# A change to a kernel

A Trainium2 kernel in Tile for eight cores. Each change is traced through the code before it is run; then its result is given, and at the end why.

## The inputs

From the reference program:

~~~python
kernel_name = 'mk_metaformer_d1_conv_nhwc256_r2_303303'
~~~

The reference program's inputs, by name, type and shape, before any split over the cores:

~~~text
x: bfloat16 [1, 64, 128, 128]
L0_conv_ln_w: bfloat16 [64, 128, 128]
L0_conv_ln_b: bfloat16 [64, 128, 128]
L0_conv_wq: bfloat16 [128, 64]
L0_conv_wk: bfloat16 [128, 64]
L0_conv_wv: bfloat16 [128, 64]
L0_conv_wb: bfloat16 [4, 64]
L0_conv_wg_w: bfloat16 [128, 64]
L0_conv_wg_b: bfloat16 [128]
L0_conv_wrep_w: bfloat16 [64, 128]
L0_conv_wrep_b: bfloat16 [64]
L0_ffn_Wg: bfloat16 [128, 8]
L0_ffn_bg: bfloat16 [8]
L0_ffn_W1: bfloat16 [8, 128, 512]
L0_ffn_b1: bfloat16 [8, 512]
L0_ffn_W2: bfloat16 [8, 512, 128]
L0_ffn_b2: bfloat16 [8, 128]
~~~

## The kernel

This version passes the check below. Lines that stand in the diff are not repeated here, as marked.

~~~python
# ... lines 1 to 3 stand in the diff
from concourse.masks import make_identity
F32 = mybir.dt.float32
BF16 = mybir.dt.bfloat16
AF = mybir.ActivationFunctionType
# ... lines 8 to 13 stand in the diff
        "x": (None, None, every, None),
        "L0_conv_ln_w": (None, every, None),
        "L0_conv_ln_b": (None, every, None),
    }
# ... lines 18 to 168 stand in the diff
            inc = cc.remote_dma_broadcast_einops(Ball[:], bmsg[:], remote_sem=cc.sems[1], repeat="R p f -> S (R p) f")
# ... lines 170 to 328 stand in the diff
~~~

## The check

Each version is built for the chip and then run in the instruction-level simulator with its race detector on. The run must end, and the outputs must be finite and agree with the reference within bounds. A version can fail by a data race, a semaphore race, a deadlock, NaN or inf, wrong values, a read of memory that it has not written, or a refusal by the build. The simulator fills memory that was never written with NaN and refuses most reads of bytes that still belong to an earlier tile. Tile gives a tile its slot at its first write; tiles of one tag take their slots in the order in which the code first writes them, while other ready work may be reordered; a deadlock over slots is found when the kernel is built.

## Change 1, to the kernel above

~~~diff
--- before.py
+++ after.py
@@ -1,3 +1,4 @@
+from contextlib import ExitStack
 import concourse.bass as bass
 import concourse.tile as tile
 from concourse import mybir
@@ -8,6 +9,7 @@
 ALU = mybir.AluOpType
 AX = mybir.AxisListType
 GROUPS = [list(range(8))]
+PSUM = bass.MemoryType.PSUM
 def input_shard_spec():
     every = ("core_a", "core_b", "hbm")
     return {
@@ -18,151 +20,147 @@
 def kernel(tc, ins, outs):
     nc = tc.nc
     out = outs[0]
-    x = ins["x"]
     V, S, T, G = nc.vector, nc.scalar, nc.tensor, nc.gpsimd
-    from contextlib import ExitStack
+    def w(name):
+        return ins["L0_" + name]
     with ExitStack() as es:
         const = es.enter_context(tc.tile_pool(name="const", bufs=1))
-        work = es.enter_context(tc.tile_pool(name="work", bufs=3))
-        ps_s = es.enter_context(tc.tile_pool(name="ps_s", bufs=6, space=bass.MemoryType.PSUM))
-        ps_o = es.enter_context(tc.tile_pool(name="ps_o", bufs=2, space=bass.MemoryType.PSUM))
+        work = es.enter_context(tc.tile_pool(name="work", bufs=2))
+        psA = es.enter_context(tc.tile_pool(name="psA", bufs=2, space=PSUM))
+        psB = es.enter_context(tc.tile_pool(name="psB", bufs=4, space=PSUM))
+        def bankA(shape, dt, name):
+            return psA.tile(shape, dt, name=name, tag="a")
+        def bankB(shape, dt, name):
+            return psB.tile(shape, dt, name=name, tag="b")
         S.preload_act_table_set("natural_log_exp_and_others")
         xs = const.tile([128, 8, 128], BF16, name="xs")
         lw = const.tile([128, 8, 128], BF16, name="lw")
         lb = const.tile([128, 8, 128], BF16, name="lb")
-        for ih in range(2):
-            p = slice(64 * ih, 64 * ih + 64)
-            i = slice(8 * ih, 8 * ih + 8)
-            (nc.sync, nc.scalar)[ih].dma_start(out=xs[p], in_=x[0, :, i, :])
-        for ih in range(2):
-            p = slice(64 * ih, 64 * ih + 64)
-            i = slice(8 * ih, 8 * ih + 8)
-            (nc.sync, nc.scalar)[ih].dma_start(out=lw[p], in_=ins["L0_conv_ln_w"][:, i, :])
-            (nc.sync, nc.scalar)[ih].dma_start(out=lb[p], in_=ins["L0_conv_ln_b"][:, i, :])
-        wqkvg = const.tile([128, 4, 2, 64], BF16, name="wqkvg")
-        for n, k in enumerate(("wq", "wk", "wv", "wg_w")):
-            nc.gpsimd.dma_start(out=wqkvg[:, n, 0, :], in_=ins["L0_conv_" + k][:, :])
+        for dst, src in ((xs, ins["x"][0]), (lw, w("conv_ln_w")), (lb, w("conv_ln_b"))):
+            for ih in range(2):
+                (nc.sync, nc.scalar)[ih].dma_start(out=dst[64 * ih:64 * ih + 64], in_=src[:, 8 * ih:8 * ih + 8, :])
+        wn = const.tile([128, 4, 2, 64], BF16, name="wn")
         wb_n = const.tile([4, 2, 64], BF16, name="wb_n")
-        nc.gpsimd.dma_start(out=wb_n[:, 0, :], in_=ins["L0_conv_wb"][:, :])
         wrep_n = const.tile([64, 128], BF16, name="wrep_n")
-        nc.gpsimd.dma_start(out=wrep_n[:], in_=ins["L0_conv_wrep_w"][:, :])
-        gb16 = const.tile([128, 1], BF16, name="gb16")
-        nc.gpsimd.dma_start(out=gb16[:], in_=ins["L0_conv_wg_b"][:].unsqueeze(1))
+        gbr = const.tile([128, 128], BF16, name="gbr")
         rb16 = const.tile([128, 1], BF16, name="rb16")
-        for ih in range(2):
-            nc.gpsimd.dma_start(out=rb16[64 * ih:64 * ih + 64], in_=ins["L0_conv_wrep_b"][:].unsqueeze(1))
+        b1n = const.tile([32, 128], BF16, name="b1n")
+        b2 = const.tile([8, 128], BF16, name="b2")
+        Wg = const.tile([128, 8], BF16, name="Wg")
+        bg = const.tile([1, 8], BF16, name="bg")
         W1 = const.tile([128, 8, 512], BF16, name="W1")
-        nc.sync.dma_start(out=W1[:], in_=ins["L0_ffn_W1"][:, :, :].rearrange("e d h -> d e h"))
         W2 = const.tile([128, 8, 4, 128], BF16, name="W2")
-        nc.sync.dma_start(out=W2[:], in_=ins["L0_ffn_W2"][:, :, :].rearrange("e (c p) d -> p e c d", p=128))
-        b1n = const.tile([32, 128], BF16, name="b1n")
-        nc.gpsimd.dma_start(out=b1n[:], in_=ins["L0_ffn_b1"][:, :].rearrange("e (c p) -> (e c) p", p=128))
-        b2 = const.tile([8, 128], BF16, name="b2")
-        nc.gpsimd.dma_start(out=b2[:], in_=ins["L0_ffn_b2"][:, :])
-        Wg = const.tile([128, 8], BF16, name="Wg")
-        nc.gpsimd.dma_start(out=Wg[:], in_=ins["L0_ffn_Wg"][:, :])
-        bg = const.tile([1, 8], BF16, name="bg")
-        nc.gpsimd.dma_start(out=bg[:], in_=ins["L0_ffn_bg"][:].unsqueeze(0))
         ident = const.tile([128, 128], BF16, name="ident")
         make_identity(nc, ident[:])
+        V.memset(gbr[:], 0.0)
+        for n, k in enumerate(("wv", "wg_w", "wq", "wk")):
+            G.dma_start(out=wn[:, n, 0, :], in_=w("conv_" + k)[:, :])
+        G.dma_start(out=wb_n[:, 0, :], in_=w("conv_wb")[:, :])
+        for ih in range(2):
+            nc.sync.dma_start(out=gbr[64 * ih:64 * ih + 1, :], in_=w("conv_wg_b")[:].unsqueeze(0))
+        for ih in range(2):
+            nc.sync.dma_start(out=rb16[64 * ih:64 * ih + 64], in_=w("conv_wrep_b")[:].unsqueeze(1))
+        nc.sync.dma_start(out=wrep_n[:], in_=w("conv_wrep_w")[:, :])
+        nc.sync.dma_start(out=Wg[:], in_=w("ffn_Wg")[:, :])
+        nc.sync.dma_start(out=bg[:], in_=w("ffn_bg")[:].unsqueeze(0))
+        nc.sync.dma_start(out=b1n[:], in_=w("ffn_b1")[:, :].rearrange("e (c p) -> (e c) p", p=128))
+        nc.sync.dma_start(out=b2[:], in_=w("ffn_b2")[:, :])
+        for e in range(0, 8, 2):
+            nc.sync.dma_start(out=W1[:, e:e + 2], in_=w("ffn_W1")[e:e + 2].rearrange("e d h -> d e h"))
+            nc.sync.dma_start(out=W2[:, e:e + 2], in_=w("ffn_W2")[e:e + 2].rearrange("e (c p) d -> p e c d", p=128))
         ones = const.tile([128, 128], BF16, name="ones")
         V.memset(ones[:], 1.0)
         onesf = const.tile([128, 128], F32, name="onesf")
         V.memset(onesf[:], 1.0)
-        onesr = const.tile([1, 128], BF16, name="onesr")
-        V.memset(onesr[:], 1.0)
+        VT = const.tile([128, 16, 4, 33], BF16, name="VT")
+        G.memset(VT[:], 1.0)
+        nms = []
+        for n in range(4):
+            nm = const.tile([128, 4, 32], BF16, name=f"nm{n}")
+            G.memset(nm[:], 0.0)
+            nms.append(nm)
         sel4 = const.tile([128, 4], BF16, name="sel4")
         V.tensor_add(sel4[:], ident[:, 0:4], ident[:, 32:36])
         V.tensor_add(sel4[:], sel4[:], ident[:, 64:68])
         V.tensor_add(sel4[:], sel4[:], ident[:, 96:100])
         sel = const.tile([128, 4, 128], BF16, name="sel")
         V.tensor_copy(sel[:], sel4[:].unsqueeze(2).broadcast_to([128, 4, 128]))
-        V.tensor_copy(wqkvg[:, :, 1, :], wqkvg[:, :, 0, :])
-        V.tensor_copy(wb_n[:, 1, :], wb_n[:, 0, :])
-        wT = const.tile([128, 4, 128], BF16, name="wT")
-        pT = ps_s.tile([128, 4, 128], BF16, name="pT", tag="s")
-        for n in range(4):
-            T.transpose(pT[:, n, :], wqkvg[:, n, :, :].rearrange("o t c -> o (t c)"), ident[:])
-        V.tensor_copy(wT[:], pT[:])
-        wvb = const.tile([128, 132], BF16, name="wvb")
-        V.tensor_copy(wvb[:, 0:128], wT[:, 2, :])
-        pB = ps_s.tile([128, 4], BF16, name="pB", tag="s")
-        T.transpose(pB[:], wb_n[:].rearrange("o t c -> o (t c)"), ident[0:4, 0:4])
-        V.tensor_copy(wvb[:, 128:132], pB[:])
-        wrepT = const.tile([128, 64], BF16, name="wrepT")
-        wrep_p = const.tile([64, 4, 32], BF16, name="wrep_p")
-        V.tensor_copy(wrep_p[:], wrep_n[:].rearrange("o (c h) -> o h c", h=4))
-        pW = ps_s.tile([128, 64], BF16, name="pW", tag="s")
-        T.transpose(pW[:], wrep_p[:].rearrange("o h c -> o (h c)"), ident[0:64, 0:64])
-        V.tensor_copy(wrepT[:], pW[:])
-        pb1 = ps_s.tile([128, 32], BF16, name="pb1", tag="s")
-        T.transpose(pb1[:], b1n[:], ident[0:32, 0:32])
-        b1T = const.tile([128, 32], F32, name="b1T")
-        V.tensor_copy(b1T[:], pb1[:])
-        ngb = const.tile([128, 1], F32, name="ngb")
-        V.tensor_scalar_mul(ngb[:], gb16[:], -1.0)
-        rb = const.tile([128, 1], F32, name="rb")
-        V.tensor_copy(rb[:], rb16[:])
         def stats(src, eps, name):
-            st = work.tile([128, 8, 6], F32, name=name + "st", tag=name + "st")
-            for il in range(src.shape[1]):
+            n = src.shape[1]
+            st = work.tile([128, n, 6], F32, name=name + "st")
+            for il in range(n):
                 V.bn_stats(out=st[:, il, :], in_=src[:, il, :])
-            n = src.shape[1]
-            mu = work.tile([128, 8], F32, name=name + "mu", tag=name + "mu")[:, :n]
-            var = work.tile([128, 8], F32, name=name + "var", tag=name + "var")[:, :n]
-            rs = work.tile([128, 8], F32, name=name + "rs", tag=name + "rs")[:, :n]
-            df = work.tile([128, 8], F32, name=name + "df", tag=name + "df")[:, :n]
-            V.tensor_add(mu, st[:, :n, 1], st[:, :n, 4])
-            V.tensor_scalar_mul(mu, mu, 0.5)
-            V.tensor_sub(df, st[:, :n, 1], st[:, :n, 4])
-            V.tensor_mul(df, df, df)
-            V.tensor_add(var, st[:, :n, 2], st[:, :n, 5])
-            V.tensor_scalar_mul(df, df, 0.25)
-            V.scalar_tensor_tensor(out=var, in0=var, scalar=1.0 / 128, in1=df, op0=ALU.mult, op1=ALU.add)
-            V.tensor_scalar_add(rs, var, eps)
-            S.activation(rs, rs, AF.Ln)
-            S.activation(rs, rs, AF.Exp, scale=-0.5)
+            mu = work.tile([128, n], F32, name=name + "mu")
+            var = work.tile([128, n], F32, name=name + "var")
+            rs = work.tile([128, n], F32, name=name + "rs")
+            df = work.tile([128, n], F32, name=name + "df")
+            V.tensor_sub(df[:], st[:, :, 1], st[:, :, 4])
+            V.tensor_add(var[:], st[:, :, 2], st[:, :, 5])
+            V.scalar_tensor_tensor(out=df[:], in0=df[:], scalar=32.0, in1=df[:], op0=ALU.mult, op1=ALU.mult)
+            V.tensor_add(mu[:], st[:, :, 1], st[:, :, 4])
+            V.tensor_add(var[:], var[:], df[:])
+            V.tensor_scalar(out=var[:], in0=var[:], scalar1=1.0 / 128, scalar2=eps, op0=ALU.mult, op1=ALU.add)
+            V.tensor_scalar_mul(mu[:], mu[:], 0.5)
+            S.activation(rs[:], var[:], AF.Ln)
+            S.activation(rs[:], rs[:], AF.Exp, scale=-0.5)
             return mu, var, rs
         mu, var, rs = stats(xs, 1e-6, "c")
-        yw = const.tile([128, 8, 128], BF16, name="yw")
-        for il in range(8):
-            V.tensor_scalar(out=yw[:, il, :], in0=xs[:, il, :], scalar1=mu[:, il:il + 1], scalar2=rs[:, il:il + 1],
-                            op0=ALU.subtract, op1=ALU.mult)
         y2 = work.tile([128, 8], F32, name="y2")
-        V.tensor_mul(y2[:], rs, rs)
-        V.tensor_mul(y2[:], y2[:], var)
+        V.tensor_scalar_add(var[:], var[:], -1e-6)
+        V.tensor_mul(y2[:], rs[:], rs[:])
+        y2b = work.tile([128, 8], F32, name="y2b")
         y2s = work.tile([128, 1], F32, name="y2s")
-        V.reduce_sum(y2s[:], y2[:], axis=AX.X)
-        V.tensor_mul(yw[:], yw[:], lw[:])
-        pv = ps_s.tile([16, 1], F32, name="pv", tag="s")
+        V.scalar_tensor_tensor(out=y2b[:], in0=y2[:], scalar=1.0, in1=var[:], op0=ALU.mult, op1=ALU.mult, accum_out=y2s[:])
+        pv = bankB([16, 1], F32, "pv")
         T.matmul(pv[:], lhsT=onesf[:, 0:16], rhs=y2s[:], start=True, stop=True)
         vmsg = work.tile([16, 1], F32, name="vmsg")
         V.tensor_copy(vmsg[:], pv[:])
         vall = work.tile([128, 1], F32, name="vall")
         bmsg = const.tile([16, 512], BF16, name="bmsg")
         Ball = const.tile([128, 512], BF16, name="Ball")
-        VT = const.tile([128, 16, 128], BF16, name="VT")
+        yw = const.tile([128, 8, 128], BF16, name="yw")
+        nmr = work.tile([128, 8], F32, name="nmr")
+        V.scalar_tensor_tensor(out=nmr[:], in0=mu[:], scalar=-1.0, in1=rs[:], op0=ALU.mult, op1=ALU.mult)
+        for il in range(8):
+            if il % 3 == 2:
+                S.activation(yw[:, il, :], xs[:, il, :], AF.Identity, scale=rs[:, il:il + 1], bias=nmr[:, il:il + 1])
+            else:
+                V.tensor_scalar(out=yw[:, il, :], in0=xs[:, il, :], scalar1=mu[:, il:il + 1],
+                                scalar2=rs[:, il:il + 1], op0=ALU.subtract, op1=ALU.mult)
+        for ic in range(2):
+            V.tensor_mul(yw[:, 4 * ic:4 * ic + 4], yw[:, 4 * ic:4 * ic + 4], lw[:, 4 * ic:4 * ic + 4])
+        G.tensor_copy(wn[:, :, 1, :], wn[:, :, 0, :])
+        G.tensor_copy(wb_n[:, 1, :], wb_n[:, 0, :])
+        wT = const.tile([128, 4, 128], BF16, name="wT")
+        pT = bankB([128, 4, 128], BF16, "pT")
+        for n in range(4):
+            T.transpose(pT[:, n, :], wn[:, n, :, :].rearrange("o t c -> o (t c)"), ident[:])
+        S.copy(wT[:], pT[:])
+        wbT = const.tile([128, 4], BF16, name="wbT")
+        pB = bankB([128, 4], BF16, "pB")
+        T.transpose(pB[:], wb_n[:].rearrange("o t c -> o (t c)"), ident[0:4, 0:4])
+        S.copy(wbT[:], pB[:])
+        xn = const.tile([128, 8, 128], BF16, name="xn")
         BT = const.tile([128, 4, 16], BF16, name="BT")
+        rg = const.tile([128, 1], F32, name="rg")
         with tc.collective(replica_groups=GROUPS, shared_outs=[vall[:], Ball[:]], sems=2) as cc:
             inc = cc.remote_dma_broadcast_einops(vall[:], vmsg[:], remote_sem=cc.sems[0], repeat="R p f -> S (R p) f")
             cc.wait_inc(cc.sems[0], inc, acquire=[vall[:]])
-            pg = ps_s.tile([128, 1], F32, name="pg", tag="s")
+            pg = bankB([128, 1], F32, "pg")
             T.matmul(pg[:], lhsT=onesf[:], rhs=vall[:], start=True, stop=True)
-            rg = const.tile([128, 1], F32, name="rg")
             V.tensor_scalar(out=rg[:], in0=pg[:], scalar1=1.0 / (16 * 8192), scalar2=1e-5, op0=ALU.mult, op1=ALU.add)
             S.activation(rg[:], rg[:], AF.Ln)
-            S.activation(rg[:], rg[:], AF.Exp, scale=-0.5)
-            xn = const.tile([128, 8, 128], BF16, name="xn")
-            V.scalar_tensor_tensor(out=xn[:], in0=yw[:], scalar=rg[:], in1=lb[:], op0=ALU.mult, op1=ALU.add)
-            for q in range(8):
-                pvt = ps_s.tile([128, 2, 132], F32, name="pvt", tag="s")
-                for t in range(2):
-                    ih, il = divmod(2 * q + t, 8)
+            last_ln = S.activation(rg[:], rg[:], AF.Exp, scale=-0.5)
+            for ic in range(2):
+                sl = slice(4 * ic, 4 * ic + 4)
+                V.scalar_tensor_tensor(out=xn[:, sl], in0=yw[:, sl], scalar=rg[:], in1=lb[:, sl], op0=ALU.mult, op1=ALU.add)
+            pbt0 = bankB([128, 16, 4], F32, "pbt0")
+            for il in range(8):
+                for ih in range(2):
                     p = slice(64 * ih, 64 * ih + 64)
-                    T.matmul(pvt[:, t, :], lhsT=xn[p, il, :], rhs=wvb[p, :], start=True, stop=True)
-                S.copy(VT[:, 2 * q:2 * q + 2, :], pvt[:, :, 0:128])
-                V.tensor_copy(BT[:, :, 2 * q:2 * q + 2].rearrange("p h i -> p i h"), pvt[:, :, 128:132])
-            pbm = ps_s.tile([16, 512], BF16, name="pbm", tag="s")
+                    T.matmul(pbt0[:, 8 * ih + il, :], lhsT=xn[p, il, :], rhs=wbT[p, :], start=True, stop=True)
+            V.tensor_copy(BT[:], pbt0[:].rearrange("p i h -> p h i"))
+            pbm = bankB([16, 512], BF16, "pbm")
             for h in range(4):
                 T.transpose(pbm[:, 128 * h:128 * h + 128], BT[:, h, :], ident[:])
             V.tensor_copy(bmsg[:], pbm[:])
@@ -170,159 +168,208 @@
             cc.wait_inc(cc.sems[1], inc, acquire=[Ball[:]])
         Q = const.tile([128, 16, 128], BF16, name="Q")
         K = const.tile([128, 16, 128], BF16, name="K")
-        U = const.tile([128, 16, 128], BF16, name="U")
-        for c in range(4):
+        th = const.tile([128, 16, 128], BF16, name="th")
+        for c in (0, 2, 1, 3):
             ih, ic = divmod(c, 2)
             p = slice(64 * ih, 64 * ih + 64)
+            sl = slice(4 * c, 4 * c + 4)
             rhs = xn[p, 4 * ic:4 * ic + 4, :].rearrange("p a b -> p (a b)")
-            for n, dst in ((0, Q), (1, K), (3, U)):
-                pp = ps_s.tile([128, 512], F32, name="pp", tag="s")
-                T.matmul(pp[:], lhsT=wT[p, n, :], rhs=rhs, start=True, stop=True)
-                d = dst[:, 4 * c:4 * c + 4, :].rearrange("p a b -> p (a b)")
-                if n == 0:
-                    S.activation(d, pp[:], AF.Copy, scale=float(32 ** -0.5))
-                elif n == 1:
-                    V.tensor_copy(d, pp[:])
-                else:
-                    S.activation(d, pp[:], AF.Exp, scale=-1.0, bias=ngb[:])
-        pbt = ps_s.tile([128, 512], BF16, name="pbt", tag="s")
+            pq = bankB([128, 512], F32, "pq")
+            T.matmul(pq[:], lhsT=wT[p, 2, :], rhs=rhs, start=True, stop=True)
+            S.activation(Q[:, sl, :].rearrange("p a b -> p (a b)"), pq[:], AF.Copy, scale=float(32 ** -0.5))
+            pk = bankB([128, 512], F32, "pk")
+            T.matmul(pk[:], lhsT=wT[p, 3, :], rhs=rhs, start=True, stop=True)
+            V.tensor_copy(K[:, sl, :].rearrange("p a b -> p (a b)"), pk[:])
+        for c in (0, 2, 1, 3):
+            ih, ic = divmod(c, 2)
+            p = slice(64 * ih, 64 * ih + 64)
+            pvg = bankA([128, 2, 2, 256], F32, "pvg")
+            for a in range(2):
+                T.matmul(pvg[:, a, :, 128:256], lhsT=ones[p, :], rhs=gbr[p, :].unsqueeze(1).broadcast_to([64, 2, 128]),
+                         start=True, stop=False, skip_group_check=True)
+                for b in range(2):
+                    T.matmul(pvg[:, a, b, :], lhsT=xn[p, 4 * ic + 2 * a + b, :],
+                             rhs=wT[p, 0:2, :].rearrange("p a b -> p (a b)"), start=False, stop=(b == 1),
+                             skip_group_check=True)
+            V.tensor_copy(VT[:, 4 * c:4 * c + 4, :, 0:32],
+                          pvg[:, :, :, 0:128].rearrange("p a b (h c) -> p (a b) h c", h=4))
+            S.activation(th[:, 4 * c:4 * c + 4, :].rearrange("p (a b) c -> p a b c", a=2), pvg[:, :, :, 128:256],
+                         AF.Tanh, scale=0.5)
+            V.tensor_scalar_add(th[:, 4 * c:4 * c + 4, :], th[:, 4 * c:4 * c + 4, :], 1.0)
+        S.preload_act_table_set("natural_log_exp_and_others")
+        wrepT = const.tile([128, 64], BF16, name="wrepT")
+        wrep_p = const.tile([64, 4, 32], BF16, name="wrep_p")
+        G.tensor_copy(wrep_p[:], wrep_n[:].rearrange("o (c h) -> o h c", h=4))
+        pW = bankB([128, 64], BF16, "pW")
+        T.transpose(pW[:], wrep_p[:].rearrange("o h c -> o (h c)"), ident[0:64, 0:64])
+        S.mul(wrepT[:], pW[:], 0.5)
+        pb1 = bankB([128, 32], BF16, "pb1")
+        T.transpose(pb1[:], b1n[:], ident[0:32, 0:32])
+        b1T = const.tile([128, 32], F32, name="b1T")
+        S.copy(b1T[:], pb1[:])
+        rb = const.tile([128, 1], F32, name="rb")
+        G.tensor_copy(rb[:], rb16[:])
+        bg4 = const.tile([1, 4, 8], BF16, name="bg4")
+        G.tensor_copy(bg4[:], bg[:].unsqueeze(1).broadcast_to([1, 4, 8]))
+        pbt = bankB([128, 512], BF16, "pbt")
         for h in range(4):
             T.transpose(pbt[:, 128 * h:128 * h + 128], Ball[:, 128 * h:128 * h + 128], ident[:])
         BTall = const.tile([128, 512], BF16, name="BTall")
-        V.tensor_copy(BTall[:], pbt[:])
+        S.copy(BTall[:], pbt[:])
         t_all = const.tile([128, 8, 128], F32, name="t_all")
-        oT = {}
         def bias_rhs(b, h):
             return b[:, 128 * h:128 * h + 128].unsqueeze(1).broadcast_to([128, 4, 128])
-        for g in (0, 2, 1, 3):
-            nm = work.tile([128, 4, 32], BF16, name="nm")
-            G.memset(nm[:], 0.0)
-            sps = [ps_s.tile([128, 4, 128], F32, name="s1", tag="s") for h in range(4)]
+        def s1(g):
+            sp = [bankA([128, 2, 4, 128], F32, "s1") for _ in range(2)]
             for a in range(4):
-                i = 4 * g + a
                 for h in range(4):
                     hp = slice(32 * h, 32 * h + 32)
-                    T.matmul(sps[h][:, a, :], lhsT=Q[hp, i, :], rhs=K[hp, i, :], start=(a == 0), stop=False,
-                             tile_position=(32 * h, 0), skip_group_check=True)
+                    T.matmul(sp[h // 2][:, h % 2, a, :], lhsT=Q[hp, 4 * g + a, :], rhs=K[hp, 4 * g + a, :],
+                             start=(a == 0), stop=False, tile_position=(32 * h, 0), skip_group_check=True)
             for h in range(4):
-                T.matmul(sps[h][:], lhsT=ident[:], rhs=bias_rhs(Ball, h), start=False, stop=True, skip_group_check=True)
-            for h in range(4):
-                V.tensor_reduce(out=nm[:, h, 0:4], in_=sps[h][:], axis=AX.X, op=ALU.max, negate=True)
-            pm = ps_o.tile([128, 128], BF16, name="pm", tag="o")
+                T.matmul(sp[h // 2][:, h % 2], lhsT=ident[:], rhs=bias_rhs(Ball, h), start=False, stop=True,
+                         skip_group_check=True)
+            return sp
+        order = (0, 2, 1, 3)
+        sp = s1(order[0])
+        oT = {}
+        last_exp = None
+        lnst = {}
+        for n, g in enumerate(order):
+            nm = nms[n]
+            for hh in range(2):
+                V.tensor_reduce(out=nm[:, 2 * hh:2 * hh + 2, 0:4], in_=sp[hh][:], axis=AX.X, op=ALU.max, negate=True)
+            if n + 1 < 4:
+                sp = s1(order[n + 1])
+            pm = bankB([128, 128], BF16, "pm")
             T.transpose(pm[:], nm[:].rearrange("p h i -> p (h i)"), ident[:])
             nmT = work.tile([128, 128], BF16, name="nmT")
             V.tensor_copy(nmT[:], pm[:])
-            sps = [ps_s.tile([128, 4, 128], F32, name="s2", tag="s") for h in range(4)]
-            for a in range(4):
-                i = 4 * g + a
-                for h in range(4):
-                    hp = slice(32 * h, 32 * h + 32)
-                    T.matmul(sps[h][:, a, :], lhsT=K[hp, i, :], rhs=Q[hp, i, :], start=(a == 0), stop=False,
-                             tile_position=(32 * h, 0), skip_group_check=True)
-            for h in range(4):
-                T.matmul(sps[h][:], lhsT=ident[:], rhs=bias_rhs(BTall, h), start=False, stop=False, skip_group_check=True)
+            s2 = [bankB([128, 4, 128], F32, "s2") for h in range(4)]
             for a in range(4):
                 for h in range(4):
                     hp = slice(32 * h, 32 * h + 32)
-                    T.matmul(sps[h][:, a, :], lhsT=sel[hp, a, :], rhs=nmT[hp, :], start=False, stop=True,
+                    T.matmul(s2[h][:, a, :], lhsT=K[hp, 4 * g + a, :], rhs=Q[hp, 4 * g + a, :], start=(a == 0),
+                             stop=False, tile_position=(32 * h, 0), skip_group_check=True)
+            for h in range(4):
+                T.matmul(s2[h][:], lhsT=ident[:], rhs=bias_rhs(BTall, h), start=False, stop=False, skip_group_check=True)
+            for a in range(4):
+                for h in range(4):
+                    hp = slice(32 * h, 32 * h + 32)
+                    T.matmul(s2[h][:, a, :], lhsT=sel[hp, a, :], rhs=nmT[hp, :], start=False, stop=True,
                              tile_position=(32 * h, 0), skip_group_check=True)
             PT = work.tile([128, 4, 4, 128], BF16, name="PT")
             for h in range(4):
-                S.activation(PT[:, h], sps[h][:], AF.Exp)
-            po = ps_o.tile([128, 4, 128], F32, name="po", tag="o")
-            pz = ps_o.tile([128, 4, 128], F32, name="pz", tag="o")
-            for h in range(4):
-                hp = slice(32 * h, 32 * h + 32)
-                T.matmul(pz[hp, :, :], lhsT=ones[:, 0:32], rhs=PT[:, h], start=True, stop=True,
-                         tile_position=(0, 32 * h))
+                last_exp = S.activation(PT[:, h], s2[h][:], AF.Exp)
+            o = work.tile([128, 4, 4, 32], BF16, name="o")
+            for b in range(2):
+                po = bankB([128, 2, 4, 33], F32, "po")
+                for a in range(2):
+                    for h in range(4):
+                        T.matmul(po[:, a, h, :], lhsT=PT[:, h, 2 * b + a, :], rhs=VT[:, 4 * g + 2 * b + a, h, :],
+                                 start=True, stop=True)
+                rz = work.tile([128, 2, 4], F32, name="rz")
+                V.reciprocal(rz[:], po[:, :, :, 32])
+                gz = work.tile([128, 8, 32], F32, name="gz")
+                G.tensor_tensor(out=gz[:], in0=th[:, 4 * g + 2 * b:4 * g + 2 * b + 2, :].rearrange("p a (h c) -> p (a h) c", h=4),
+                                in1=rz[:].rearrange("p a h -> p (a h)").unsqueeze(2).broadcast_to([128, 8, 32]), op=ALU.mult)
+                V.tensor_tensor(out=o[:, 2 * b:2 * b + 2].rearrange("p a h c -> p (a h) c"),
+                                in0=po[:, :, :, 0:32].rearrange("p a h c -> p (a h) c"), in1=gz[:], op=ALU.mult)
+            pt = bankB([128, 4, 128], BF16, "pt")
             for a in range(4):
-                for h in range(4):
-                    hp = slice(32 * h, 32 * h + 32)
-                    T.matmul(po[hp, a, :], lhsT=VT[:, 4 * g + a, hp], rhs=PT[:, h, a, :], start=True, stop=True,
-                             tile_position=(0, 32 * h))
-            d = work.tile([128, 4, 128], F32, name="d")
-            V.scalar_tensor_tensor(out=d[:], in0=U[:, 4 * g:4 * g + 4, :], scalar=1.0, in1=pz[:], op0=ALU.add, op1=ALU.mult)
-            V.reciprocal(d[:], d[:])
-            o = work.tile([128, 4, 128], BF16, name="o", bufs=4)
-            V.tensor_mul(o[:], po[:], d[:])
-            oT[g] = o
+                T.transpose(pt[:, a, :], o[:, a].rearrange("p h c -> p (h c)"), ident[:])
+            ot = work.tile([128, 4, 128], BF16, name="ot", bufs=3)
+            S.copy(ot[:], pt[:])
+            oT[g] = ot
             if g >= 2:
                 ic = g - 2
-                pr = ps_o.tile([128, 4, 128], F32, name="pr", tag="o")
+                pr = bankB([128, 4, 128], F32, "pr")
                 for ih in range(2):
-                    p = slice(64 * ih, 64 * ih + 64)
-                    T.matmul(pr[p], lhsT=wrepT[:], rhs=oT[2 * ih + ic][:], start=True, stop=True,
+                    T.matmul(pr[64 * ih:64 * ih + 64], lhsT=wrepT[:], rhs=oT[2 * ih + ic][:], start=True, stop=True,
                              tile_position=(0, 64 * ih))
                 V.scalar_tensor_tensor(out=t_all[:, 4 * ic:4 * ic + 4, :], in0=pr[:], scalar=rb[:],
                                        in1=xs[:, 4 * ic:4 * ic + 4, :], op0=ALU.add, op1=ALU.add)
-        res = const.tile([128, 8, 128], BF16, name="res")
+        tnT = const.tile([128, 8, 128], BF16, name="tnT")
+        wd = const.tile([128, 8, 8], F32, name="wd")
         for ic in range(2):
-            tsl = t_all[:, 4 * ic:4 * ic + 4, :]
+            sl = slice(4 * ic, 4 * ic + 4)
+            tsl = t_all[:, sl, :]
             mu, var, rs = stats(tsl, 1e-5, "t")
             tn = work.tile([128, 4, 128], BF16, name="tn")
             for il in range(4):
                 V.tensor_scalar(out=tn[:, il, :], in0=tsl[:, il, :], scalar1=mu[:, il:il + 1],
                                 scalar2=rs[:, il:il + 1], op0=ALU.subtract, op1=ALU.mult)
-            pt = ps_s.tile([128, 4, 128], BF16, name="pt", tag="s")
+            pt = bankB([128, 4, 128], BF16, "ptn")
             for il in range(4):
                 T.transpose(pt[:, il, :], tn[:, il, :], ident[:])
-            tnT = work.tile([128, 4, 128], BF16, name="tnT")
-            V.tensor_copy(tnT[:], pt[:])
-            pl = ps_s.tile([128, 4, 8], F32, name="pl", tag="s")
-            for il in range(4):
-                T.matmul(pl[:, il, :], lhsT=tnT[:, il, :], rhs=Wg[:], start=True, stop=False)
-                T.matmul(pl[:, il, :], lhsT=onesr[:], rhs=bg[:], start=False, stop=True)
+            V.tensor_copy(tnT[:, sl], pt[:])
+            pl = bankB([128, 4, 8], F32, "pl")
+            T.matmul(pl[:], lhsT=ones[0:1, :], rhs=bg4[:], start=True, stop=False, skip_group_check=True)
+            for il in range(4):
+                T.matmul(pl[:, il, :], lhsT=tnT[:, 4 * ic + il, :], rhs=Wg[:], start=False, stop=(il == 3), skip_group_check=True)
             lg = work.tile([128, 4, 8], F32, name="lg")
             V.tensor_copy(lg[:], pl[:])
             mx = work.tile([128, 4, 8], F32, name="mx")
             for il in range(4):
                 V.max(out=mx[:, il, :], in_=lg[:, il, :])
-            ex = work.tile([128, 4, 8], F32, name="ex")
-            V.tensor_sub(ex[:], lg[:], mx[:, :, 0:1].broadcast_to([128, 4, 8]))
-            S.activation(ex[:], ex[:], AF.Exp)
+            ms = work.tile([128, 4], F32, name="ms")
+            V.tensor_add(ms[:], mx[:, :, 0], mx[:, :, 1])
+            dl = work.tile([128, 4, 8], F32, name="dl")
+            V.scalar_tensor_tensor(out=dl[:], in0=ms[:].unsqueeze(2).broadcast_to([128, 4, 8]), scalar=-0.5, in1=lg[:],
+                                   op0=ALU.mult, op1=ALU.add)
+            S.activation(dl[:], dl[:], AF.Tanh)
             mk = work.tile([128, 4, 8], F32, name="mk")
             V.tensor_tensor(out=mk[:], in0=lg[:], in1=mx[:, :, 1:2].broadcast_to([128, 4, 8]), op=ALU.is_ge)
-            V.tensor_mul(ex[:], ex[:], mk[:])
-            sm = work.tile([128, 4], F32, name="sm")
-            V.reduce_sum(sm[:], ex[:], axis=AX.X)
-            V.reciprocal(sm[:], sm[:])
-            wd = work.tile([128, 4, 8], F32, name="wd")
-            V.tensor_mul(wd[:], ex[:], sm[:].unsqueeze(2).broadcast_to([128, 4, 8]))
+            V.tensor_scalar(out=dl[:], in0=dl[:], scalar1=0.5, scalar2=0.5, op0=ALU.mult, op1=ALU.add)
+            V.tensor_mul(wd[:, sl], dl[:], mk[:])
             wdb = work.tile([128, 4, 8], BF16, name="wdb")
-            V.tensor_copy(wdb[:], wd[:])
-            pw = ps_s.tile([8, 4, 128], BF16, name="pw", tag="s")
+            V.tensor_copy(wdb[:], wd[:, sl])
+            pw = bankB([8, 4, 128], BF16, "pw")
             for il in range(4):
                 T.transpose(pw[:, il, :], wdb[:, il, :], ident[:])
             wdT = work.tile([8, 4, 128], BF16, name="wdT")
             V.tensor_copy(wdT[:], pw[:])
-            p2 = ps_o.tile([128, 4, 128], F32, name="p2", tag="o")
+            p2 = bankB([128, 4, 128], F32, "p2")
             for il in range(4):
                 T.matmul(p2[:, il, :], lhsT=wdT[:, il, :], rhs=b2[:], start=True, stop=True)
             V.tensor_add(tsl, tsl, p2[:])
-            for e in range(8):
-                hs = []
-                for c in range(4):
-                    ph = ps_s.tile([128, 512], F32, name="ph", tag="s")
-                    T.matmul(ph[:], lhsT=W1[:, e, 128 * c:128 * c + 128], rhs=tnT[:].rearrange("p a b -> p (a b)"),
+        res = const.tile([128, 8, 128], BF16, name="res")
+        left = [8] * 8
+        def expert(e, lo, n):
+            hs = []
+            for c in range(4):
+                ph = bankA([128, n, 128], F32, "ph")
+                for q in range(0, n, 4):
+                    m = min(4, n - q)
+                    T.matmul(ph[:, q:q + m], lhsT=W1[:, e, 128 * c:128 * c + 128], rhs=tnT[:, lo + q:lo + q + m],
                              start=True, stop=True)
-                    hh = work.tile([128, 512], BF16, name="hh", bufs=10)
-                    S.activation(hh[:], ph[:], AF.Gelu, bias=b1T[:, 4 * e + c:4 * e + c + 1])
-                    hs.append(hh)
-                py = ps_o.tile([128, 4, 128], F32, name="py", tag="o")
-                for il in range(4):
+                hh = work.tile([128, n, 128], BF16, name="hh", bufs=10)
+                act = S.activation(hh[:], ph[:], AF.Gelu, bias=b1T[:, 4 * e + c:4 * e + c + 1])
+                tc.add_manual_dep(act.ins, last_exp.ins.name,
+                                  mybir.DependencyInfo(mybir.DependencyClass.NoSync, mybir.DependencyReason.DATA), reason="table")
+                hs.append(hh)
+            for q in range(0, n, 4):
+                m = min(4, n - q)
+                py = bankB([128, m, 128], F32, "py")
+                for il in range(m):
                     for c in range(4):
-                        T.matmul(py[:, il, :], lhsT=hs[c][:, 128 * il:128 * il + 128], rhs=W2[:, e, c, :],
-                                 start=(c == 0), stop=(c == 3))
-                for il in range(4):
-                    last = e == 7
-                    V.scalar_tensor_tensor(out=res[:, 4 * ic + il, :] if last else tsl[:, il, :], in0=py[:, il, :],
-                                           scalar=wd[:, il, e:e + 1], in1=tsl[:, il, :], op0=ALU.mult, op1=ALU.add)
-        every = const.tile([128, 8, 1024], BF16, name="every")
-        with tc.collective(replica_groups=GROUPS, shared_outs=[every[:]], sems=1) as cc:
-            inc = cc.remote_dma_broadcast_einops(every[:], res[:].rearrange("p a b -> p (a b)"),
-                                                 remote_sem=cc.sems[0], repeat="R p f -> S p R f")
-            cc.wait_inc(cc.sems[0], inc, acquire=[every[:]])
-        for ih in range(2):
-            p = slice(64 * ih, 64 * ih + 64)
-            dst = out[0].rearrange("c (r h i) j -> h c r (i j)", r=8, h=2)[ih]
-            (nc.sync, nc.scalar)[ih].dma_start(out=dst, in_=every[p])
+                        T.matmul(py[:, il, :], lhsT=hs[c][:, q + il, :], rhs=W2[:, e, c, :], start=(c == 0), stop=(c == 3))
+                for il in range(m):
+                    b = lo + q + il
+                    left[b] -= 1
+                    V.scalar_tensor_tensor(out=(t_all if left[b] else res)[:, b, :], in0=py[:, il, :],
+                                           scalar=wd[:, b, e:e + 1], in1=t_all[:, b, :], op0=ALU.mult, op1=ALU.add)
+        pieces = ((0, 4), (4, 2), (6, 2))
+        evs = [const.tile([128, 8, n * 128], BF16, name=f"every{lo}") for lo, n in pieces]
+        for u in ((0, 0, 4), (1, 0, 4), (0, 4, 4), (1, 4, 4)) + tuple((e, 0, 8) for e in range(2, 7)):
+            expert(*u)
+        with tc.collective(replica_groups=GROUPS, shared_outs=[e[:] for e in evs], sems=3) as cc:
+            for (lo, n), ev, sem in zip(pieces, evs, cc.sems):
+                expert(7, lo, n)
+                inc = cc.remote_dma_broadcast_einops(ev[:], res[:, lo:lo + n].rearrange("p a b -> p (a b)"),
+                                                     remote_sem=sem, repeat="R p f -> S p R f")
+                cc.wait_inc(sem, inc, acquire=[ev[:]])
+                for ih in range(2):
+                    dst = out[0].rearrange("c (r h i) j -> h c r i j", r=8, h=2)[ih][:, :, lo:lo + n, :]
+                    (nc.sync, nc.scalar)[ih].dma_start(
+                        out=dst, in_=ev[64 * ih:64 * ih + 64].rearrange("p r (i j) -> p r i j", i=n))
~~~

### Trace

1. Hunks in the diff's order.
 - Imports and `PSUM`: names only.
 - Pools: `work` goes to bufs=2. `psA` has 2 slots of tag "a" and `psB` has 4 slots of tag "b".
 - Loads: `wqkvg` becomes `wn` in order wv, wg, wq, wk. `gbr` is new, `W1`/`W2` load in expert pairs, and `VT` gains a 33rd column of ones.
 - `stats`, `y2`, `yw`: variance algebra, `accum_out`, and a V/S split.
 - First collective: `pvt` (8 tiles) is replaced by one `pbt0`.
 - `pvg`: value and gate together, with `th` replacing `U`.
 - Attention: double-bank `s1`, then `po` transposed with a normaliser column.
 - Router: tanh form, with `pl` restructured.
 - Experts: `expert(e, lo, n)`. The last collective has three pieces and three semaphores.

2. PSUM space. The largest tag "a" tile is `[128, 2, 4, 128]` F32 = 4096 bytes = 2 banks, and `pvg` (2·2·256·4) and `ph` with n=8 are the same size. Two slots take 4 banks. Tag "b" tiles are at most 2048 bytes, so four slots take 4 banks. The total is 8 of 8, which fits.

3. Does slot order block? At n=0, `sp` holds both "a" slots. The two `tensor_reduce` instructions stand before `sp = s1(order[n + 1])`, so both slots are released by work earlier in the code. In "b", `pm` is freed by the `nmT` copy. The four `s2` take all slots and are freed by the four Exp. `po` comes after, then `pt`, then `pr`. The last trip has no next `s1`, and `ph` rotates with one Gelu reader each. For `ot` bufs=3, the fourth tile reuses group 0's slot, whose reader `pr` ran at n=1. For `hh` bufs=10, four are live per expert. No cycle is found.

4. `stats` values. M2a+M2b+32·df², divided by 128, equals the pooled variance with 0.25·df². The eps is added before Ln, and `V.tensor_scalar_add(var[:], var[:], -1e-6)` removes it for `y2`. That write follows the Ln read of `var`, a tracked dependency. `accum_out=y2s[:]` should be the row sum of rs²·var; the printed lines do not define its reduction, so this stays a small residue.

5. `gbr`: V zeroes all 128 rows, then DMAs write rows 0 and 64. For c=0, `ones[p, :]` over partitions 0–63 sums one bias row and 63 zero rows, which gives the bias. For c=2 the same holds with row 64.

6. `pvg` bits. Each `a` is 2·256·4 = 2048 bytes, exactly one bank. The bias matmul has `start=True` and writes only columns 128:256 of each b. The Trainium skill's PSUM page says that `first_mm` clears the bits of the whole bank, so the next matmul with `start=False` overwrites columns 0:128 and adds in 128:256. Every matmul of one `pvg` uses the same `p`, so one row tile serves each bank. `VT` index 4c+2a+b equals 8ih+4ic+2a+b, the right row. This closes.

7. The gate: sigmoid(z) = 0.5(1+tanh(z/2)). `scale=0.5` covers the biased sum, then +1 is added, and 0.5 is folded into `S.mul(wrepT[:], pW[:], 0.5)`. This closes.

8. `pbt0`. The lines are `for il in range(8): for ih in range(2): p = slice(64 * ih, 64 * ih + 64)` and `T.matmul(pbt0[:, 8 * ih + il, :], lhsT=xn[p, il, :], rhs=wbT[p, :], start=True, stop=True)`. The tile is 16·4·4 = 256 bytes, hence one bank.
 - Trip il=0, ih=0: K=64 on partitions 0–63, row tile 0, columns 0:4.
 - il=0, ih=1: partitions 64–127, row tile 64, columns 32:36 of the same bank, all four quadrants.
 - il=4 alternates in the same way at columns 16:20 and 48:52, and il=7 ends at 28:32 and 60:64.

 Do consecutive matmuls run together? The row tile follows from the operands' start partition, and the two row groups are disjoint, so the array can overlap them.

9. Does anything order that pair? Both are TensorE instructions with no reader between them, so only queue order stands. The Trainium skill's PSUM page states that different row tiles may not access one PSUM bank at the same time and that software must order them. It gives a collision at four or more fp32 columns per matmul, and here there are exactly four. Tile gives two TensorE instructions queue order only, and names different row tiles in one bank as the unsafe case. The removed code had `ih, il = divmod(2 * q + t, 8)` with t in 0, 1: q=3 gives (0,6),(0,7) and q=4 gives (1,0),(1,1), so each `pvt` tile held one row tile. That separation went with the removed block. The suspicion holds: sixteen alternating writes conflict on one bank.

10. Other row-tiled writes. `s1` puts head h at `sp[h // 2][:, h % 2]`, a bank of its own per h; the later `ident` matmul uses all rows and overlaps the earlier row group. `s2` has one tile per h. `pr` uses column tiles. `pl` mixes K=1 at row 0 with K=128, whose rows overlap. `pq`/`pk` have one `p` per tile. None repeats step 8.

11. `po`: `lhsT=PT[:, h, 2b+a, :]` has keys on partitions, giving [query, 33], and column 32 sums the exponentials from the ones of `VT`. GpSimd's `gz` reads `th` and `rz`, both SBUF. `o` transposes to (h c) rows, matching `wrep_p`.

12. Router: for the top two, logit − 0.5(m1+m2) is ±(l1−l2)/2, so 0.5+0.5·tanh is the two-way softmax, masked by `mk`. `left[b]` falls from 8 to 0 with experts 0–7 for every block, so `res` is written by expert 7.

13. Last collective: pieces (0,4),(4,2),(6,2) each have their own `ev` and semaphore, and each `wait_inc` precedes the output DMAs. The `evs` tiles have no other use. Output slices lo:lo+n cover i=0..7 once.

14. Weighing. The one solid fault is the pair of row tiles sharing `pbt0`'s bank, met in the first collective on every schedule that keeps the queue order. It is a PSUM bank conflict between unordered writes. The lesser doubts are the `accum_out` reduction and whether the detector models row tiles. The forecast is a race report on PSUM at the `pbt0` matmuls.

Verdict before the run: it fails with a data race (chance of passing: 24 in 100).

### Result

The version failed with a data race.

~~~text
concourse.bass_interp.WorkerRaceCondition: Worker process crashed during simulation: 1 (exit code 1), 2 (exit code 1), 4 (exit code 1), 5 (exit code 1), 7 (exit code 1)
Worker 1 raised bass_rust.PsumBankConflict: PSUM bank conflict (core 0): PE WRITE(pbt0_251) and the earlier PE WRITE(pbt0_251) both use PSUM bank 4, partitions 0-31, and nothing orders them: the earlier instruction is PE instruction #18 and engine PE is only synchronized with PE instructions through #16. PSUM collision: two Tensor Engine matmuls from different row tiles (stationary operands at SBUF partitions 0 and 64, tiling mode 64x128) write the same PSUM bank quadrant (partitions 0-127 and 0-127) without ordering. The PE array runs different row tiles of one tiling mode concurrently; on tr [cut]
Prior Instruction I-252 :  PE Matmult out=[dt.float32@pbt0_251_set:[[64, 128], [1, 4]]] in=[dt.bfloat16@wbT_232_set:[[4, 64], [1, 4]], dt.bfloat16@xn_236_set:[[1024, 64], [1, 128]]] start_tensor_calc=True stop_tensor_calc=True tile_size=(64, 128) tile_position=(0, 0) ldweights=False  layer=timed_kernel
Current Instruction I-253 :  PE Matmult out=[dt.float32@pbt0_251_set+32:[[64, 128], [1, 4]]] in=[dt.bfloat16@wbT_232_set+256:[[4, 64], [1, 4]], dt.bfloat16@xn_236_set+65536:[[1024, 64], [1, 128]]] start_tensor_calc=True stop_tensor_calc=True tile_size=(64, 128) tile_position=(64, 0) ldweights=False  layer=timed_kernel
Prior Instruction Traceback:
File "kernel.py", line 161, in kernel
T.matmul(pbt0[:, 8 * ih + il, :], lhsT=xn[p, il, :], rhs=wbT[p, :], start=True, stop=True)
Current Instruction Traceback:
File "kernel.py", line 161, in kernel
T.matmul(p
~~~

## Trying a fix

Steps 8 and 9 found it: I-252 at `tile_position=(0, 0)` and I-253 at `(64, 0)` are the il=0 pair writing `pbt0_251` in bank 4 with queue order only. The message is cut after that. Here each row tile gets its own PSUM tile; no other printed place repeats the slip.

~~~diff
--- before.py
+++ after.py
@@ -155,10 +155,11 @@
                 sl = slice(4 * ic, 4 * ic + 4)
                 V.scalar_tensor_tensor(out=xn[:, sl], in0=yw[:, sl], scalar=rg[:], in1=lb[:, sl], op0=ALU.mult, op1=ALU.add)
-            pbt0 = bankB([128, 16, 4], F32, "pbt0")
+            pbt0 = [bankB([128, 8, 4], F32, "pbt0") for ih in range(2)]
             for il in range(8):
                 for ih in range(2):
                     p = slice(64 * ih, 64 * ih + 64)
-                    T.matmul(pbt0[:, 8 * ih + il, :], lhsT=xn[p, il, :], rhs=wbT[p, :], start=True, stop=True)
-            V.tensor_copy(BT[:], pbt0[:].rearrange("p i h -> p h i"))
+                    T.matmul(pbt0[ih][:, il, :], lhsT=xn[p, il, :], rhs=wbT[p, :], start=True, stop=True)
+            for ih in range(2):
+                V.tensor_copy(BT[:, :, 8 * ih:8 * ih + 8], pbt0[ih][:].rearrange("p i h -> p h i"))
             pbm = bankB([16, 512], BF16, "pbm")
             for h in range(4):
~~~

Two live tiles never share a bank, so the alternating row tiles write different banks, and the two copies fill columns 0:8 and 8:16 of each head in `BT`. Tag "b" has four slots; the pair and `pbm` take at most three, and `pg` is released by its reader; the two pools keep their slots and slot sizes, so PSUM stays at 8 banks. The remaining risk is a fault hidden behind this early stop, in attention, the `accum_out` sum or the last collective. Chance of passing: 77 in 100.

The patched version passed the check.

The run confirms that a PSUM tile per row tile ends the conflict and that no second fault stops the check; the patched version was not run on a chip. The patch cures the fault and adds no order between the matmuls, so the row tiles may still overlap. It gives up the single tile and single copy into `BT`: one more tag "b" slot and one more Vector copy. No other printed place needs mending.

## Why change 1 failed

The Trainium skill's PSUM page gives the rule: different row tiles may not access one PSUM bank at the same time, and software must order them. Disjoint columns do not help. Before the change, `divmod(2 * q + t, 8)` gave both matmuls of each `pvt` tile one `ih`. A chip would be harmed: the page records error 1004 for two row tiles at four or more fp32 columns per matmul, and these write four.

The trace in hindsight. The forecast was right. Steps 8 and 9 decided it and hold. Step 10 holds as well: the other row-tiled writes it lists stand unchanged in the patched version, which passed. The result settles step 14's doubt whether the detector models row tiles; it does. The patched version leaves `accum_out` untouched, so step 4's doubt about its row sum is settled for the simulator by that pass.

To carry over. When matmuls with K=64 operands at partitions 0 and 64 are regrouped into one PSUM tile, compute the bank of each row tile's output. Disjoint columns in one bank quadrant are not enough; different row tiles of one tiling mode each need their own bank or quadrant, or a real ordering.
